# A change to a kernel

A Trainium2 kernel in Tile for eight cores. Each change is traced through the code before it is run; then its result is given, and at the end why.

## The inputs

From the reference program:

~~~python
kernel_name = 'mk_recurrent_d1_jaxref_r8_f9e0ab'
_drawn_inputs = setup_float32
def setup_float32(seed: int=0):
    np.random.seed(seed)
    _w = jnp.asarray
    def _L0_attn_setup():
        import jax, jax.numpy as jnp
        import numpy as np
        B, S, D, H = (2, 256, 128, 16)
        HD = D // H
        key = jax.random.key(0)
        ks = jax.random.split(key, 5)
        x = jax.random.normal(ks[0], (B, S, D), dtype=jnp.float32)
        qk_w = jax.random.normal(ks[1], (D, 2 * D), dtype=jnp.float32) * 0.02
        qk_b = jnp.zeros((2 * D,), dtype=jnp.float32)
        v_w = jax.random.normal(ks[2], (D, D), dtype=jnp.float32) * 0.02
        cproj_w = jax.random.normal(ks[3], (D, D), dtype=jnp.float32) * 0.02
        resid_gain = jnp.ones((1, H, 1, 1), dtype=jnp.float32)
        skip_gain = jnp.ones((1, H, 1, 1), dtype=jnp.float32)
        centre_gain = jnp.ones((1, H, 1, 1), dtype=jnp.float32)
        return {'x': x, 'qk_w': qk_w, 'qk_b': qk_b, 'v_w': v_w, 'cproj_w': cproj_w, 'resid_gain': resid_gain, 'skip_gain': skip_gain, 'centre_gain': centre_gain}
    _L0_attn_in = _L0_attn_setup()
    def _L0_ffn_setup():
        import jax, jax.numpy as jnp
        import numpy as np
        CAPACITY_FACTOR = 1.25
        key = jax.random.key(0)
        k1, k2, k3, k4 = jax.random.split(key, 4)
        B, S, D, E, H = (2, 256, 128, 16, 512)
        inputs = jax.random.normal(k1, (B, S, D), dtype=jnp.float32)
        gate_w = jax.random.normal(k2, (E, D), dtype=jnp.float32) / np.float32(np.sqrt(D))
        w1 = jax.random.normal(k3, (E, D, H), dtype=jnp.float32) / np.float32(np.sqrt(D))
        w2 = jax.random.normal(k4, (E, H, D), dtype=jnp.float32) / np.float32(np.sqrt(H))
        return {'inputs': inputs, 'gate_w': gate_w, 'w1': w1, 'w2': w2}
    _L0_ffn_in = _L0_ffn_setup()
    _d = {'L0_attn_x': _L0_attn_in['x'], 'L0_attn_qk_w': _L0_attn_in['qk_w'], 'L0_attn_qk_b': _L0_attn_in['qk_b'], 'L0_attn_v_w': _L0_attn_in['v_w'], 'L0_attn_cproj_w': _L0_attn_in['cproj_w'], 'L0_attn_resid_gain': _L0_attn_in['resid_gain'], 'L0_attn_skip_gain': _L0_attn_in['skip_gain'], 'L0_attn_centre_gain': _L0_attn_in['centre_gain'], 'L0_ffn_gate_w': _L0_ffn_in['gate_w'], 'L0_ffn_w1': _L0_ffn_in['w1'], 'L0_ffn_w2': _L0_ffn_in['w2']}
    _x0 = _d['L0_attn_x']
    _d['L0_attn_x'] = jax.random.normal(jax.random.fold_in(jax.random.key(0), 1), (4, 512, 128), dtype=_x0.dtype)
    del _x0
    return _d
def setup_float32(seed=0):
    import zlib
    import numpy as np
    out = dict(_drawn_inputs(seed))
    spreads = {'L0_attn_qk_b': (0.0, 0.8),
     'L0_attn_resid_gain': (1.0, 0.6),
     'L0_attn_skip_gain': (1.0, 0.6),
     'L0_attn_centre_gain': (1.0, 0.6)}
    factors = {'L0_attn_qk_w': 8.0,
     'L0_attn_v_w': 8.0,
     'L0_attn_cproj_w': 8.0,
     'L0_ffn_gate_w': 8.0,
     'L0_ffn_w1': 8.0,
     'L0_ffn_w2': 8.0}
    for name, (base, spread) in spreads.items():
        noise = np.random.default_rng([zlib.crc32(name.encode()), seed]).standard_normal(out[name].shape)
        drawn = base * np.exp(spread * noise) if base else spread * noise
        out[name] = jnp.asarray(drawn.astype(out[name].dtype))
    for name, factor in factors.items():
        out[name] = (out[name] * factor).astype(out[name].dtype)
    return out
def setup_inputs():
    return {k: jnp.asarray(v).astype(jnp.bfloat16) for k, v in setup_float32(0).items()}
~~~

## The kernel

This version passes the check below.

~~~python
import ml_dtypes
import numpy as np
import concourse.bass as bass
from concourse import mybir
AF = mybir.ActivationFunctionType
ALU = mybir.AluOpType
AX = mybir.AxisListType
BF = mybir.dt.bfloat16
FH = mybir.dt.float16
F32 = mybir.dt.float32
NPBF = ml_dtypes.bfloat16
SCALE = float(1.0 / np.sqrt(8.0))
NEG = -30000.0
CAP = 160
GROUPS = [list(range(8))]
def input_shard_spec():
    ex = ("core_a", "core_b", "hbm")
    return {
        "L0_attn_x": (("core_a", "core_b"), None, None),
        "L0_ffn_w1": (ex, None, None),
        "L0_ffn_w2": (ex, None, None),
    }
def _const_b2():
    linc = (np.arange(128)[:, None] <= np.arange(128)[None, :]).astype(float)
    onesu = np.tile((np.arange(32)[None, :] // 8 == np.arange(4)[:, None]).reshape(1, 128), (128, 1)).astype(float)
    row = np.arange(128)
    c8, e8 = row // 16, row % 16
    colf, ef = np.arange(256) // 16, np.arange(256) % 16
    tabs = []
    for ch in range(2):
        tabs.append(((ef[None, :] == e8[:, None]) & ((c8 + 8 * ch)[:, None] < colf[None, :])).astype(float))
    exph = np.zeros((128, 128))
    exph[:16] = (np.arange(128)[None, :] // 8 == np.arange(16)[:, None])
    ew = np.tile(16.0 - np.arange(16), (128, 1))
    return np.concatenate([onesu, linc, ew, exph, tabs[0], tabs[1]], axis=1).astype(NPBF)
def _const_f32():
    p = np.arange(128)
    um = np.stack([((p % 32) // 8 == u) for u in range(4)], 1).astype(np.float32)
    sl = np.zeros((128, 20), np.float32)
    for R in range(8):
        for e in range(2):
            sl[:, 2 * R + e] = 322 * R + 161 * e + 1 + p
    for j in range(4):
        R = 2 * j + p // 64
        e = (p % 64) // 32
        sl[:, 16 + j] = 322 * R + 161 * e + 129 + p % 32
    out = np.zeros((8, 128, 282), np.float32)
    j = np.arange(256)
    for R in range(8):
        out[R, :, 0:4] = um
        out[R, :, 4:24] = sl - 1288.0
        out[R, :, 24] = 2576.0 - 322 * R
        out[R, :, 25] = 322 * R - 1288.0
        out[R, :, 26:282] = 1.0 / (4 * (j // 2) + 2 * (R % 2) + j % 2 + 1.0)
    return out
def _const_half():
    out = np.zeros((2, 128, 64 + 256 + 64))
    k = np.arange(128)[:, None]
    c = np.arange(64)[None, :]
    for r in range(2):
        ok = k <= 4 * (c // 2) + 2 * r + c % 2
        out[r, :, 0:64] = np.where(ok, 0.0, NEG)
        out[r, :, 64:128] = ok
        out[r, :, 128:320] = 1.0
        for t in range(2):
            out[r, :, 320 + 32 * t:352 + 32 * t] = (k == 4 * np.arange(32)[None, :] + 2 * r + t)
    return out.astype(NPBF)
def _slot_row():
    s = np.arange(320)
    return np.tile(161 * (s // 160) + s % 160 + 1, (128, 1)).astype(np.float16)
def kernel(tc, ins, outs):
    nc = tc.nc
    V, S, G, T = nc.vector, nc.scalar, nc.gpsimd, nc.tensor
    ET = mybir.EngineType
    x, out = ins["L0_attn_x"], outs[0]
    tab_b2 = nc.inline_tensor(_const_b2(), name="tab_btwo")
    tab_f = nc.inline_tensor(_const_f32(), name="tab_f")
    tab_h = nc.inline_tensor(_const_half(), name="tab_h")
    tab_i = nc.inline_tensor(_slot_row(), name="tab_i")
    with (
        tc.sbuf_pool(name="sb", bufs=1) as sb,
        tc.sbuf_pool(name="pp", bufs=6) as pp,
        tc.psum_pool(name="psc", bufs=2) as psc,
        tc.psum_pool(name="pac", bufs=1) as pac,
        tc.psum_pool(name="pg", bufs=3) as pg,
        tc.manual_schedule(engines={ET.PE, ET.Activation, ET.DVE, ET.SP}),
    ):
        def gps(shape, dt=F32):
            return pg.tile(shape, dt, name="g", tag="g")
        def tt(name, shape, dt=F32):
            return sb.tile(shape, dt, name=name)
        xb = tt("xb", [128, 4, 128], BF)
        nc.sync.dma_start(out=xb[:], in_=x[0].rearrange("(j p) d -> p j d", p=128))
        gw = tt("gw", [16, 128], BF)
        nc.scalar.dma_start(out=gw[:], in_=ins["L0_ffn_gate_w"][:, :])
        qkw = tt("qkw", [128, 256], BF)
        nc.sync.dma_start(out=qkw[:], in_=ins["L0_attn_qk_w"][:, :])
        cc2 = tt("cc2", [128, 912], BF)
        nc.sync.dma_start(out=cc2[:, 0:400], in_=tab_b2[:, 0:400])
        qbr = tt("qbr", [1, 128], BF)
        nc.sync.dma_start(out=qbr[:], in_=ins["L0_attn_qk_b"][0:128].rearrange("(o f) -> o f", o=1))
        w1 = tt("w1", [128, 2, 512], BF)
        nc.sync.dma_start(out=w1[:], in_=ins["L0_ffn_w1"][:].rearrange("e d h -> d e h"))
        nc.sync.dma_start(out=cc2[:, 400:912], in_=tab_b2[:, 400:912])
        w2 = tt("w2", [128, 2, 4, 128], BF)
        nc.sync.dma_start(out=w2[:], in_=ins["L0_ffn_w2"][:].rearrange("e (p c) d -> p e c d", c=4))
        pid_sp = nc.sync.partition_id()
        cf = tt("cf", [128, 282])
        nc.sync.dma_start(out=cf[:], in_=tab_f[bass.ds(pid_sp, 1)].rearrange("o p f -> (o p) f"))
        ch = tt("ch", [128, 384], BF)
        nc.sync.dma_start(out=ch[:], in_=tab_h[bass.ds(pid_sp % 2, 1)].rearrange("o p f -> (o p) f"))
        vw = tt("vw", [128, 128], BF)
        nc.sync.dma_start(out=vw[:], in_=ins["L0_attn_v_w"][:, :])
        ci = tt("ci", [128, 320], FH)
        nc.sync.dma_start(out=ci[:], in_=tab_i[:, :])
        cp = tt("cp", [128, 128], BF)
        nc.sync.dma_start(out=cp[:], in_=ins["L0_attn_cproj_w"][:, :])
        gains = tt("gains", [16, 3], BF)
        with nc.allow_non_contiguous_dma(reason="16 gains"):
            for i, n in enumerate(["resid", "skip", "centre"]):
                nc.sync.dma_start(out=gains[:, i:i + 1], in_=ins[f"L0_attn_{n}_gain"][0, :, 0, :])
        xq = tt("xq", [128, 2, 128], BF)
        nc.sync.dma_start(
            out=xq[:],
            in_=x[0].rearrange("(m r t) d -> m r t d", r=2, t=2)[:, bass.ds(pid_sp % 2, 1), :, :].rearrange("m r t d -> m (r t) d"),
        )
        onesu, linc, ew = cc2[:, 0:128], cc2[:, 128:256], cc2[:, 256:272]
        exph = cc2[0:16, 272:400]
        ttab = [cc2[:, 400:656], cc2[:, 656:912]]
        maskneg, mu = ch[:, 0:64], ch[:, 64:320]
        sel = ch[:, 320:384]
        slid, crr2, cadd, rq = cf[:, 4:24], cf[:, 24:25], cf[:, 25:26], cf[:, 26:282]
        dum = tt("dum", [128, 512], BF)
        V.memset(dum[:], 0.0)
        warm = tt("warm", [128, 2], F32)
        V.memset(warm[:], 0.0)
        S.activation(warm[:, 1:2], warm[:, 0:1], AF.Exp)
        dps = psc.tile([128, 2, 512], F32, name="sc")
        def heat(n):
            for _ in range(n):
                T.matmul(dps[:, 0, :], lhsT=dum[:, 0:128], rhs=dum[:], start=True, stop=True, skip_group_check=True)
        onesb = tt("onesb", [128, 128], BF)
        V.memset(onesb[:], 1.0)
        identt = tt("identt", [128, 128], BF)
        G.affine_select(identt[:], onesb[:], pattern=[[-1, 128]], compare_op=ALU.is_equal, fill=0.0, base=0, channel_multiplier=1)
        ident = identt[:]
        pid_v = nc.vector.partition_id()
        r_v = pid_v % 2
        b_v = pid_v // 2
        vp = tt("vp", [128, 16, 160], BF)
        V.memset(vp[:], 0.0)
        heat(5)
        xt_ps = gps([128, 512], BF)
        for j in range(4):
            T.transpose(xt_ps[:, 128 * j:128 * j + 128], xb[:, j, :], ident)
        gwt_ps = gps([128, 16], BF)
        T.transpose(gwt_ps[:], gw[:], ident[0:16, 0:16])
        gwt = tt("gwt", [128, 16], BF)
        S.activation(gwt[:], gwt_ps[:], AF.Copy)
        xt = tt("xt", [128, 512], BF)
        S.activation(xt[:], xt_ps[:], AF.Copy)
        st = tt("st", [128, 4, 6])
        mv = tt("mv", [128, 4, 2])
        for j in range(4):
            V.bn_stats(st[:, j, :], xb[:, j, :])
        sg_ps = gps([128, 16])
        T.matmul(sg_ps[:], lhsT=onesb[:], rhs=gwt[:], start=True, stop=True)
        heat(1)
        lg = gps([128, 4, 16])
        for j in range(4):
            T.matmul(lg[:, j, :], lhsT=xt[:, 128 * j:128 * j + 128], rhs=gwt[:], start=True, stop=True)
        heat(6)
        for j in range(4):
            V.bn_aggr(mv[:, j, :], st[:, j, :])
        mus = tt("mus", [128, 4, 16])
        lgc, lmax, lz = tt("lgc", [128, 4, 16]), tt("lmax", [128, 4]), tt("lz", [128, 4, 16])
        eqw, val = tt("eqw", [128, 4, 16], BF), tt("val", [128, 4], BF)
        ve, rs, ya, yb, nmr = tt("ve", [128, 4]), tt("rs", [128, 4]), tt("ya", [128, 4]), tt("yb", [128, 4]), tt("nmr", [128, 4])
        V.tensor_scalar(ve[:], mv[:, :, 1], 1e-5, None, op0=ALU.add)
        V.tensor_scalar(rs[:].bitcast(mybir.dt.int32), ve[:].bitcast(mybir.dt.int32), -0.5, float(0x5F3759DF), op0=ALU.mult, op1=ALU.add)
        V.tensor_tensor(
            mus[:], sg_ps[:].unsqueeze(1).to_broadcast([128, 4, 16]), mv[:, :, 0:1].to_broadcast([128, 4, 16]), op=ALU.mult,
        )
        V.scalar_tensor_tensor(ya[:], rs[:], -0.5, rs[:], op0=ALU.mult, op1=ALU.mult)
        V.tensor_tensor(lgc[:], lg[:], mus[:], op=ALU.subtract)
        V.tensor_tensor(yb[:], ya[:], ve[:], op=ALU.mult)
        V.tensor_reduce(lmax[:], lgc[:], axis=AX.X, op=ALU.max)
        V.scalar_tensor_tensor(rs[:], yb[:], 1.5, rs[:], op0=ALU.add, op1=ALU.mult)
        V.tensor_tensor(lz[:], lgc[:], lmax[:].unsqueeze(2).to_broadcast([128, 4, 16]), op=ALU.subtract)
        V.scalar_tensor_tensor(eqw[:], lz[:], 0.0, ew.unsqueeze(1).to_broadcast([128, 4, 16]), op0=ALU.is_ge, op1=ALU.mult)
        V.scalar_tensor_tensor(ya[:], rs[:], -0.5, rs[:], op0=ALU.mult, op1=ALU.mult)
        V.tensor_reduce(val[:], eqw[:], axis=AX.X, op=ALU.max)
        V.tensor_tensor(yb[:], ya[:], ve[:], op=ALU.mult)
        V.scalar_tensor_tensor(rs[:], yb[:], 1.5, rs[:], op0=ALU.add, op1=ALU.mult)
        vall = tt("vall", [128, 8, 4], BF)
        with tc.collective(replica_groups=GROUPS, shared_outs=[vall[:]], sems=1, stream="a") as cc:
            inc = cc.remote_dma_broadcast_einops(vall[:], val[:], remote_sem=cc.sems[0], repeat="R p f -> S p R f")
            cc.wait_inc(cc.sems[0], inc, acquire=[vall[:]])
        V.scalar_tensor_tensor(nmr[:], mv[:, :, 0], -1.0, rs[:], op0=ALU.mult, op1=ALU.mult)
        xn = tt("xn", [128, 4, 128], BF)
        for j in range(3):
            V.tensor_scalar(xn[:, j, :], xb[:, j, :], mv[:, j, 0:1], rs[:, j:j + 1], op0=ALU.subtract, op1=ALU.mult)
        S.activation(xn[:, 3, :], xb[:, 3, :], AF.Identity, bias=nmr[:, 3:4], scale=rs[:, 3:4])
        qw4 = tt("qw4", [128, 4, 4, 32], BF)
        bq4 = tt("bq4", [1, 4, 4, 32], BF)
        um4 = onesu.rearrange("p (u c) -> p u c", u=4).unsqueeze(2)
        G.tensor_tensor(
            qw4[:], qkw[:, 0:128].rearrange("p (g c) -> p g c", g=4).unsqueeze(1).to_broadcast([128, 4, 4, 32]),
            um4.to_broadcast([128, 4, 4, 32]), op=ALU.mult,
        )
        G.tensor_tensor(
            bq4[:], qbr[:].rearrange("p (g c) -> p g c", g=4).unsqueeze(1).to_broadcast([1, 4, 4, 32]),
            um4[0:1].to_broadcast([1, 4, 4, 32]), op=ALU.mult,
        )
        mine = tt("mine", [128, 2, 128], BF)
        V.tensor_copy(mine[:], xn[:, bass.ds(r_v * 2, 2), :])
        xall = tt("xall", [128, 8, 256], BF)
        with tc.collective(replica_groups=GROUPS, shared_outs=[xall[:]], sems=1, stream="b") as cc:
            inc = cc.remote_dma_broadcast_einops(xall[:], mine[:].rearrange("p a b -> p (a b)"), remote_sem=cc.sems[0], repeat="R p f -> S p R f")
            cc.wait_inc(cc.sems[0], inc, acquire=[xall[:]])
        xnu_ps = gps([128, 512], BF)
        xnt_ps = gps([128, 512], BF)
        k_ps = gps([128, 128])
        qa_ps = psc.tile([128, 2, 512], F32, name="sc")[:, 0, :]
        qb_ps = pac.tile([128, 512], F32, name="acc")
        def qdst(u):
            return (qa_ps if u % 2 else qb_ps)[:, 256 * (u // 2):256 * (u // 2) + 256]
        for u in (0, 2, 1, 3):
            T.matmul(qdst(u), lhsT=bq4[:, u].rearrange("p g c -> p (g c)"), rhs=onesb[0:1, :].unsqueeze(1).to_broadcast([1, 2, 128]), start=(u < 2), stop=False, skip_group_check=True)
        T.transpose(xnt_ps[:, 0:128], xn[:, 0, :], ident)
        xnt = tt("xnt", [128, 512], BF)
        S.activation(xnt[:, 0:128], xnt_ps[:, 0:128], AF.Copy)
        for j in range(4):
            T.transpose(xnu_ps[:, 128 * j:128 * j + 128], xn[:, j, :], ident)
        T.matmul(k_ps[:], lhsT=qkw[:, 128:256], rhs=xnt[:, 0:128], start=True, stop=True)
        kt = tt("kt", [128, 512], BF)
        S.activation(kt[:, 0:128], k_ps[:], AF.Copy)
        m16 = tt("m16", [128, 16, 16], BF)
        V.tensor_tensor(
            m16[:].rearrange("p (b k) e -> p b k e", b=4),
            vall[:].rearrange("p (b r) k -> p b r k", r=2)[:, :, 0, :].unsqueeze(3).to_broadcast([128, 4, 4, 16]),
            ew.unsqueeze(1).unsqueeze(1).to_broadcast([128, 4, 4, 16]), op=ALU.is_equal,
        )
        m16f = m16[:].rearrange("p c e -> p (c e)")
        xqt = tt("xqt", [128, 128, 2], BF)
        V.tensor_copy(xqt[:], xnu_ps[:].rearrange("p (m r t) -> p m r t", r=2, t=2)[:, :, bass.ds(r_v, 1), :].rearrange("p m r t -> p m (r t)"))
        xqt2 = xqt[:].rearrange("p m t -> p (m t)")
        tot_ps = dps[:, 1, 0:2]
        for c in range(2):
            T.matmul(tot_ps[:, c:c + 1], lhsT=m16f[:, 128 * c:128 * c + 128], rhs=onesb[:, 0:1], start=True, stop=True)
        tots = tt("tots", [128, 2], BF)
        V.tensor_copy(tots[:], tot_ps)
        for u in (0, 2, 1, 3):
            T.matmul(qdst(u), lhsT=qw4[:, u].rearrange("p g c -> p (g c)"), rhs=xqt2, start=False, stop=True, skip_group_check=True)
        cnt = gps([128, 256])
        T.matmul(cnt[:], lhsT=linc, rhs=m16f, start=True, stop=False)
        for c in range(2):
            T.matmul(cnt[:], lhsT=tots[:, c:c + 1].to_broadcast([128, 128]), rhs=ttab[c], start=False, stop=(c == 1))
        for j in range(1, 4):
            T.transpose(xnt_ps[:, 128 * j:128 * j + 128], xn[:, j, :], ident)
        gbase = tt("gbase", [128, 16])
        V.tensor_scalar(
            gbase[:].rearrange("p (b k) -> p b k", b=4), vall[:].rearrange("p (b r) k -> p b r k", r=2)[:, :, 0, :],
            -161.0, crr2, op0=ALU.mult, op1=ALU.add,
        )
        qm = tt("qm", [128, 2, 2, 256], BF)
        V.tensor_copy(qm[:, :, 0, :], qb_ps[:].rearrange("p (v w) -> p v w", v=2))
        S.activation(qm[:, :, 1, :], qa_ps.rearrange("p (v w) -> p v w", v=2), AF.Copy)
        S.activation(xnt[:, 128:512], xnt_ps[:, 128:512], AF.Copy)
        prod = tt("prod", [128, 16, 16])
        V.tensor_tensor(prod[:], cnt[:].rearrange("p (c e) -> p c e", c=16), m16[:], op=ALU.mult)
        loc = tt("loc", [128, 16])
        V.tensor_reduce(loc[:], prod[:], axis=AX.X, op=ALU.add)
        gt, gsl = tt("gt", [128, 16]), tt("gsl", [128, 16])
        V.tensor_tensor(gt[:], loc[:], gbase[:], op=ALU.add)
        V.scalar_tensor_tensor(gsl[:], loc[:], CAP + 0.5, gt[:], op0=ALU.is_le, op1=ALU.mult)
        chunks = []
        for kb, us in ((0, 2), (1, 2), (2, 4), (3, 4)):
            for v in range(4 // us):
                for a in range(2):
                    chunks.append((a, kb, list(range(us * v, us * v + us))))
        live = {}
        qmu = qm[:].rearrange("p v w c -> p (v w) c")
        def scores(i):
            a, kb, us = chunks[i]
            n, w = len(us), 256 - 64 * kb
            sc = psc.tile([128, 2, 512], F32, name="sc")
            for gi in range(2):
                g = 2 * a + gi
                T.matmul(
                    sc[:, gi, 0:n * w], lhsT=kt[32 * g:32 * g + 32, 128 * kb:128 * kb + 128],
                    rhs=qmu[32 * g:32 * g + 32, us[0]:us[0] + n, 64 * kb:256], start=True, stop=False, skip_group_check=True,
                )
            for gi in range(2):
                T.matmul(
                    sc[:, gi, 0:n * w].rearrange("p (u w) -> p u w", u=n)[:, :, 0:64], lhsT=ident,
                    rhs=maskneg.unsqueeze(1).to_broadcast([128, n, 64]), start=False, stop=True, skip_group_check=True,
                )
            live[i] = sc
        def expo(i):
            a, kb, us = chunks[i]
            ncol = len(us) * (256 - 64 * kb)
            sc = live[i]
            pt = pp.tile([128, 2, 512], BF, name="pt")
            S.activation(pt[:, :, 0:ncol], sc[:, :, 0:ncol], AF.Exp, scale=SCALE)
            live[i] = pt
        vpf = vp[:].rearrange("p h c -> p (h c)")
        def pv(i):
            _, kb, us = chunks[2 * i]
            w = 256 - 64 * kb
            pts = [live.pop(2 * i), live.pop(2 * i + 1)]
            for n, u in enumerate(us):
                for kind in range(2):
                    for g in range(4):
                        o = (kb * 4 + g) * 160 + 32 * u
                        T.matmul(
                            acc[32 * g:32 * g + 32, 256 * kind + 64 * kb:256 * kind + 256],
                            lhsT=(vpf[:, o:o + 32] if kind == 0 else onesu[:, 32 * u:32 * u + 32]),
                            rhs=pts[g // 2][:, g % 2, n * w:n * w + w],
                            start=(kind == 0 and u == 0 and kb == 0), stop=(u == 3 and kb == 3), skip_group_check=True,
                        )
        oh = tt("oh", [128, 16, 320], BF)
        def hot(c):
            eng = G if c in (5, 10, 15) else V
            eng.tensor_scalar(oh[:, c, :], ci[:], gsl[:, c:c + 1], None, op0=ALU.is_equal)
        def disp(c):
            T.matmul(xd_ps[:], lhsT=xall[:, c // 2, 128 * (c % 2):128 * (c % 2) + 128], rhs=oh[:, c, :], start=(c == 0), stop=(c == 15))
        oht = tt("oht", [128, 20, 256], BF)
        def hott(c):
            eng = G if c in (3, 7, 11, 15, 19) else V
            eng.tensor_scalar(oht[:, c, :], gr[:], slid[:, c:c + 1], None, op0=ALU.is_equal)
        ht = tt("ht", [128, 2, 4, 160], BF)
        def ffn1(e, half, eng):
            h_ps = gps([128, 2, 160])
            for k in range(2):
                T.matmul(h_ps[:, k, :], lhsT=w1[:, e, 2 * half + k::4], rhs=xd[:, 160 * e:160 * e + 160], start=True, stop=True)
            dst = ht[:, e, 2 * half:2 * half + 2, :]
            if eng is V:
                V.tensor_scalar(dst, h_ps[:], 0.0, None, op0=ALU.max)
            else:
                S.activation(dst, h_ps[:], AF.Relu)
        scores(0)
        expo(0)
        scores(1)
        k2_ps = pac.tile([128, 512], F32, name="acc")
        T.matmul(k2_ps[:, 0:384], lhsT=qkw[:, 128:256], rhs=xnt[:, 128:512], start=True, stop=True)
        S.activation(kt[:, 128:512], k2_ps[:, 0:384], AF.Copy)
        v_ps = gps([128, 512])
        for j in range(4):
            T.matmul(v_ps[:, 128 * j:128 * j + 128], lhsT=xnt[:, 128 * j:128 * j + 128], rhs=vw[:], start=True, stop=True)
        for c in range(16):
            hot(c)
        gso = tt("gso", [128, 4], FH)
        V.tensor_scalar(gso[:], gsl[:].rearrange("p (b k) -> p b k", b=4)[:, bass.ds(b_v, 1), :].rearrange("p b k -> p (b k)"), cadd, None, op0=ALU.add)
        V.tensor_tensor(lz[:], lz[:], rs[:].unsqueeze(2).to_broadcast([128, 4, 16]), op=ALU.mult)
        xd_ps = gps([128, 320])
        expo(1)
        S.activation(
            vp[:].rearrange("p h (u c) -> p h u c", u=4)[:, :, :, 0:8],
            v_ps[:].rearrange("p (h u e) -> p h u e", u=4, e=8), AF.Copy,
        )
        vn = tt("vn", [128, 4, 16, 8], BF)
        G.tensor_copy(vn[:].rearrange("p j (g u) e -> p (j g) u e", u=4), vp[:].rearrange("p h (u c) -> p h u c", u=4)[:, :, :, 0:8])
        acc = pac.tile([128, 512], F32, name="acc")
        scores(2)
        for c in range(0, 4):
            disp(c)
        expo(2)
        scores(3)
        for c in range(4, 9):
            disp(c)
        expo(3)
        for c in range(9, 12):
            disp(c)
        scores(4)
        for c in range(12, 16):
            disp(c)
        gr_ps = gps([128, 2, 128])
        for kb in range(4):
            T.matmul(
                gr_ps[:, :, 32 * kb:32 * kb + 32], lhsT=gso[:, kb:kb + 1].to_broadcast([128, 128]),
                rhs=sel.rearrange("p (t m) -> p t m", t=2), start=(kb == 0), stop=True, skip_group_check=True,
            )
        expo(4)
        le = tt("le", [128, 4, 16])
        S.activation(le[:], lz[:], AF.Exp)
        gr = tt("gr", [128, 256], FH)
        xd = tt("xd", [128, 320], BF)
        V.tensor_copy(xd[:], xd_ps[:])
        V.tensor_copy(gr[:], gr_ps[:].rearrange("p t m -> p (t m)"))
        pv(0)
        scores(5)
        for c in (3, 7, 11, 15, 19):
            hott(c)
        ffn1(0, 0, V)
        ffn1(0, 1, S)
        expo(5)
        scores(6)
        ffn1(1, 0, V)
        ffn1(1, 1, V)
        eo = tt("eo", [128, 384], BF)
        eos = [tt("eoa", [128, 8, 128], BF), tt("eob", [128, 8, 128], BF), tt("eoc", [64, 8, 128], BF)]
        expo(6)
        with tc.collective(replica_groups=GROUPS, shared_outs=[e[:] for e in eos], sems=3, stream="c") as cc:
            for e in range(2):
                eo_ps = gps([128, 128])
                for c in range(4):
                    T.matmul(eo_ps[:], lhsT=ht[:, e, c, 0:128], rhs=w2[:, e, c, :], start=(c == 0), stop=(c == 3))
                V.tensor_copy(eo[:, 128 * e:128 * e + 128], eo_ps[:])
                cc.remote_dma_broadcast_einops(eos[e][:], eo[:, 128 * e:128 * e + 128], remote_sem=cc.sems[e], repeat="R p f -> S p R f")
                if e == 0:
                    scores(7)
            et_ps = gps([64, 128])
            for c in range(4):
                for e in range(2):
                    T.matmul(et_ps[32 * e:32 * e + 32, :], lhsT=ht[:, e, c, 128:160], rhs=w2[:, e, c, :], start=(c == 0), stop=(c == 3), skip_group_check=True)
            V.tensor_copy(eo[0:64, 256:384], et_ps[:])
            cc.remote_dma_broadcast_einops(eos[2][:], eo[0:64, 256:384], remote_sem=cc.sems[2], repeat="R p f -> S p R f")
            for e in range(3):
                cc.wait_inc(cc.sems[e], 16, acquire=[eos[e][:]])
        expo(7)
        pv(1)
        hott(0)
        hott(1)
        hott(2)
        hott(4)
        psum_ = tt("psum_", [128, 4])
        V.tensor_reduce(psum_[:], le[:], axis=AX.X, op=ALU.add)
        pn = tt("pn", [128, 4])
        hott(5)
        V.reciprocal(pn[:], psum_[:])
        p2 = tt("p2", [128, 4, 2], BF)
        hott(6)
        V.tensor_copy(p2[:, :, 0], pn[:])
        hott(8)
        V.tensor_tensor(p2[:, :, 1], pn[:], p2[:, :, 0], op=ALU.subtract)
        scores(8)
        expo(8)
        pv(2)
        scores(9)
        pq_ps = gps([128, 2, 2])
        for t in range(2):
            for kb in range(4):
                T.matmul(pq_ps[32 * kb:32 * kb + 32, t, :], lhsT=sel[:, 32 * t:32 * t + 32], rhs=p2[:, kb, :], start=True, stop=True)
        gn_ps = gps([128, 3])
        T.matmul(gn_ps[:], lhsT=exph, rhs=gains[:], start=True, stop=True)
        for c in (9, 10):
            hott(c)
        ph = tt("ph", [128, 2])
        V.tensor_reduce(ph[:], pq_ps[:], axis=AX.X, op=ALU.add)
        gn = tt("gn", [128, 3])
        V.tensor_copy(gn[:], gn_ps[:])
        V.tensor_scalar(ph[:], ph[:], 0.5, None, op0=ALU.mult)
        cprg = tt("cprg", [128, 128], BF)
        V.tensor_scalar(cprg[:], cp[:], gn[:, 0:1], None, op0=ALU.mult)
        expo(9)
        uv_ps = gps([128, 256])
        for kb in range(4):
            T.matmul(
                uv_ps[:, 64 * kb:256], lhsT=vn[:, kb].rearrange("p h e -> p (h e)"),
                rhs=mu[:, 0:256 - 64 * kb], start=(kb == 0), stop=(kb == 3), skip_group_check=True,
            )
        vq_ps = gps([128, 256])
        T.matmul(vq_ps[:], lhsT=vw[:], rhs=xqt2, start=True, stop=True)
        scores(10)
        pv(3)
        uv = tt("uv", [128, 256])
        V.scalar_tensor_tensor(uv[:], uv_ps[:], gn[:, 2:3], rq, op0=ALU.mult, op1=ALU.mult)
        for c in (12, 13):
            hott(c)
        bs = tt("bs", [128, 128, 2], BF)
        V.scalar_tensor_tensor(bs[:].rearrange("p m t -> p (m t)"), vq_ps[:], gn[:, 1:2], uv[:], op0=ALU.mult, op1=ALU.subtract)
        for c in (14, 16, 17, 18):
            hott(c)
        expo(10)
        rsum = tt("rsum", [128, 256])
        at = tt("at", [128, 128, 2], BF)
        atf = at[:].rearrange("p m t -> p (m t)")
        def normal(lo, hi):
            V.reciprocal(rsum[:, lo:hi], acc[:, 256 + lo:256 + hi])
            V.tensor_tensor(atf[:, lo:hi], acc[:, lo:hi], rsum[:, lo:hi], op=ALU.mult)
        normal(0, 128)
        gq_ps = gps([128, 2, 128])
        et = tt("et", [128, 4, 128], BF)
        def comb(c):
            rhs = eos[c % 2][:, c // 2, :] if c < 16 else et[:, c - 16, :]
            for t in range(2):
                T.matmul(gq_ps[:, t, :], lhsT=oht[:, c, 128 * t:128 * t + 128], rhs=rhs, start=(c == 0 and t == 0), stop=(c == 19), skip_group_check=True)
        scores(11)
        expo(11)
        for c in range(0, 16, 2):
            comb(c)
        pv(4)
        for c in range(1, 16, 2):
            comb(c)
        ev = eos[2][:].rearrange("p (j r) f -> p j r f", r=2)
        V.tensor_copy(et[0:64, :, :], ev[:, :, 0, :])
        V.tensor_copy(et[64:128, :, :], ev[:, :, 1, :])
        normal(128, 192)
        for c in range(16, 20):
            comb(c)
        s_ps = gps([128, 2, 128])
        for t in range(2):
            T.matmul(s_ps[:, t, :], lhsT=bs[:, :, t], rhs=cp[:], start=(t == 0), stop=False, skip_group_check=True)
        pv(5)
        normal(192, 256)
        th = tt("th", [128, 2, 128])
        wg = tt("wg", [128, 2, 128])
        for t in range(2):
            S.activation(th[:, t, :], gq_ps[:, t, :], AF.Tanh, scale=ph[:, t:t + 1])
        V.scalar_tensor_tensor(wg[:], th[:], 1.0, gq_ps[:], op0=ALU.add, op1=ALU.mult)
        y = tt("y", [128, 2, 128])
        fin = tt("fin", [128, 256], BF)
        for t in range(2):
            T.matmul(s_ps[:, t, :], lhsT=at[:, :, t], rhs=cprg[:], start=False, stop=True, skip_group_check=True)
        for t in range(2):
            V.scalar_tensor_tensor(y[:, t, :], s_ps[:, t, :], ph[:, t:t + 1], wg[:, t, :], op0=ALU.mult, op1=ALU.mult)
        V.tensor_tensor(fin[:], y[:].rearrange("p a b -> p (a b)"), xq[:].rearrange("p a b -> p (a b)"), op=ALU.add)
        fall = sb.tile([128, 8, 256], BF, name="fall")
        with tc.collective(replica_groups=GROUPS, shared_outs=[fall[:]], sems=2, stream="d") as cc:
            for h in range(2):
                hs = slice(64 * h, 64 * h + 64)
                cc.remote_dma_broadcast_einops(fall[hs], fin[hs], remote_sem=cc.sems[h], repeat="R p f -> S p R f")
            for h in range(2):
                hs = slice(64 * h, 64 * h + 64)
                cc.wait_inc(cc.sems[h], 16, acquire=[fall[hs]])
                (nc.sync if h == 0 else nc.scalar).dma_start(
                    out=out[:].rearrange("b (m r t) d -> m b r (t d)", r=2, t=2)[hs],
                    in_=fall[hs].rearrange("p (b r) f -> p b r f", r=2),
                )
~~~

## The check

Each version is built for the chip and then run in the instruction-level simulator with its race detector on. The run must end, and the outputs must be finite and agree with the reference within bounds. A version can fail by a data race, a semaphore race, a deadlock, NaN or inf, wrong values, a read of memory that it has not written, or a refusal by the build. The simulator fills memory that was never written with NaN and refuses most reads of bytes that still belong to an earlier tile. Tile gives a tile its slot at its first write; tiles of one tag take their slots in the order in which the code first writes them, while other ready work may be reordered; a deadlock over slots is found when the kernel is built.

## Change 1, to the kernel above

~~~diff
--- before.py
+++ after.py
@@ -11,7 +11,9 @@
 NPBF = ml_dtypes.bfloat16
 SCALE = float(1.0 / np.sqrt(8.0))
 NEG = -30000.0
+FAR = -1e30
 CAP = 160
+BOUND = 70.0
 GROUPS = [list(range(8))]
 def input_shard_spec():
     ex = ("core_a", "core_b", "hbm")
@@ -32,7 +34,8 @@
     exph = np.zeros((128, 128))
     exph[:16] = (np.arange(128)[None, :] // 8 == np.arange(16)[:, None])
     ew = np.tile(16.0 - np.arange(16), (128, 1))
-    return np.concatenate([onesu, linc, ew, exph, tabs[0], tabs[1]], axis=1).astype(NPBF)
+    hind = (np.arange(128)[:, None] // 8 == np.arange(32)[None, :]).astype(float)
+    return np.concatenate([onesu, linc, ew, exph, tabs[0], tabs[1], hind], axis=1).astype(NPBF)
 def _const_f32():
     p = np.arange(128)
     um = np.stack([((p % 32) // 8 == u) for u in range(4)], 1).astype(np.float32)
@@ -95,13 +98,13 @@
         nc.scalar.dma_start(out=gw[:], in_=ins["L0_ffn_gate_w"][:, :])
         qkw = tt("qkw", [128, 256], BF)
         nc.sync.dma_start(out=qkw[:], in_=ins["L0_attn_qk_w"][:, :])
-        cc2 = tt("cc2", [128, 912], BF)
+        cc2 = tt("cc2", [128, 944], BF)
         nc.sync.dma_start(out=cc2[:, 0:400], in_=tab_b2[:, 0:400])
         qbr = tt("qbr", [1, 128], BF)
         nc.sync.dma_start(out=qbr[:], in_=ins["L0_attn_qk_b"][0:128].rearrange("(o f) -> o f", o=1))
         w1 = tt("w1", [128, 2, 512], BF)
         nc.sync.dma_start(out=w1[:], in_=ins["L0_ffn_w1"][:].rearrange("e d h -> d e h"))
-        nc.sync.dma_start(out=cc2[:, 400:912], in_=tab_b2[:, 400:912])
+        nc.sync.dma_start(out=cc2[:, 400:944], in_=tab_b2[:, 400:944])
         w2 = tt("w2", [128, 2, 4, 128], BF)
         nc.sync.dma_start(out=w2[:], in_=ins["L0_ffn_w2"][:].rearrange("e (p c) d -> p e c d", c=4))
         pid_sp = nc.sync.partition_id()
@@ -126,6 +129,7 @@
         )
         onesu, linc, ew = cc2[:, 0:128], cc2[:, 128:256], cc2[:, 256:272]
         exph = cc2[0:16, 272:400]
+        hind = cc2[:, 912:944]
         ttab = [cc2[:, 400:656], cc2[:, 656:912]]
         maskneg, mu = ch[:, 0:64], ch[:, 64:320]
         sel = ch[:, 320:384]
@@ -420,6 +424,10 @@
                 cc.wait_inc(cc.sems[e], 16, acquire=[eos[e][:]])
         expo(7)
         pv(1)
+        qsq = tt("qsq", [128, 4, 256], BF)
+        ksq = tt("ksq", [128, 512], BF)
+        G.tensor_tensor(qsq[:], qmu, qmu, op=ALU.mult)
+        G.tensor_tensor(ksq[:], kt[:], kt[:], op=ALU.mult)
         hott(0)
         hott(1)
         hott(2)
@@ -454,6 +462,21 @@
         cprg = tt("cprg", [128, 128], BF)
         V.tensor_scalar(cprg[:], cp[:], gn[:, 0:1], None, op0=ALU.mult)
         expo(9)
+        sq_ps = gps([64, 512])
+        for h in range(2):
+            for u in range(2):
+                T.matmul(sq_ps[0:32, 256 * h:256 * h + 256], lhsT=hind, rhs=qsq[:, 2 * h + u, :], start=(u == 0), stop=(u == 1), skip_group_check=True)
+        T.matmul(sq_ps[32:64, :], lhsT=hind, rhs=ksq[:], start=True, stop=True, skip_group_check=True)
+        sqm = tt("sqm", [64, 1], BF)
+        V.tensor_reduce(sqm[:], sq_ps[:], axis=AX.X, op=ALU.max)
+        sqt_ps = gps([1, 64], BF)
+        T.transpose(sqt_ps[:], sqm[:], ident[0:64, 0:64])
+        sqr, sqp = tt("sqr", [1, 64]), tt("sqp", [1, 32])
+        V.tensor_copy(sqr[:], sqt_ps[:])
+        V.tensor_tensor(sqp[:], sqr[:, 0:32], sqr[:, 32:64], op=ALU.mult)
+        sqx, safe = tt("sqx", [1, 1]), tt("safe", [1, 1], mybir.dt.int32)
+        V.tensor_reduce(sqx[:], sqp[:], axis=AX.X, op=ALU.max)
+        V.tensor_scalar(safe[:], sqx[:], BOUND * BOUND / (SCALE * SCALE), None, op0=ALU.is_le)
         uv_ps = gps([128, 256])
         for kb in range(4):
             T.matmul(
@@ -480,6 +503,39 @@
             V.reciprocal(rsum[:, lo:hi], acc[:, 256 + lo:256 + hi])
             V.tensor_tensor(atf[:, lo:hi], acc[:, lo:hi], rsum[:, lo:hi], op=ALU.mult)
         normal(0, 128)
+        def exact_attention():
+            fm = sb.tile([128, 2, 128], BF, name="fm")
+            V.memset(fm[:], 0.0)
+            V.memset(fm[:, 1, 0:64], FAR)
+            V.tensor_scalar(fm[:, 0, 0:64], maskneg, FAR / NEG, None, op0=ALU.mult)
+            V.tensor_scalar(fm[:, 1, 64:128], maskneg, FAR / NEG, None, op0=ALU.mult)
+            nm, sm = sb.tile([128, 32], F32, name="nm"), sb.tile([128, 32], F32, name="sm")
+            for Q in range(2):
+                nkb = 2 * Q + 2
+                for u in range(4):
+                    for g in range(4):
+                        i = 16 * Q + 4 * u + g
+                        fs = psc.tile([128, 2, 512], F32, name="sc")
+                        T.matmul(fs[:, 0, 0:128 * nkb], lhsT=qmu[32 * g:32 * g + 32, u, 128 * Q:128 * Q + 128], rhs=kt[32 * g:32 * g + 32, 0:128 * nkb], start=True, stop=False, skip_group_check=True)
+                        for d in range(2):
+                            T.matmul(fs[:, 0, 256 * Q + 128 * d:256 * Q + 128 * d + 128], lhsT=fm[:, d, :], rhs=ident, start=False, stop=True, skip_group_check=True)
+                        V.tensor_reduce(nm[:, i:i + 1], fs[:, 0, 0:128 * nkb], axis=AX.X, op=ALU.max)
+                        V.tensor_scalar(nm[:, i:i + 1], nm[:, i:i + 1], -SCALE, None, op0=ALU.mult)
+                        pf = pp.tile([128, 2, 512], BF, name="pt")
+                        S.activation(pf[:, 0, 0:128 * nkb], fs[:, 0, 0:128 * nkb], AF.Exp, scale=SCALE, bias=nm[:, i:i + 1], accum_out=sm[:, i:i + 1])
+                        V.reciprocal(sm[:, i:i + 1], sm[:, i:i + 1])
+                        V.tensor_scalar(pf[:, 0, 0:128 * nkb], pf[:, 0, 0:128 * nkb], sm[:, i:i + 1], None, op0=ALU.mult)
+                        ft = gps([128, 512], BF)
+                        for kb in range(nkb):
+                            T.transpose(ft[:, 128 * kb:128 * kb + 128], pf[:, 0, 128 * kb:128 * kb + 128], ident)
+                        V.tensor_copy(pf[:, 1, 0:128 * nkb], ft[:, 0:128 * nkb])
+                        for kb in range(nkb):
+                            o = (kb * 4 + g) * 160 + 32 * u
+                            T.matmul(
+                                acc[32 * g:32 * g + 32, 128 * Q:128 * Q + 128], lhsT=vpf[:, o:o + 32], rhs=pf[:, 1, 128 * kb:128 * kb + 128],
+                                start=(Q == 0 and u == 0 and kb == 0), stop=(u == 3 and kb == nkb - 1), skip_group_check=True,
+                            )
+            V.tensor_copy(atf, acc[:, 0:256])
         gq_ps = gps([128, 2, 128])
         et = tt("et", [128, 4, 128], BF)
         def comb(c):
@@ -504,6 +560,9 @@
             T.matmul(s_ps[:, t, :], lhsT=bs[:, :, t], rhs=cp[:], start=(t == 0), stop=False, skip_group_check=True)
         pv(5)
         normal(192, 256)
+        is_safe = nc.values_load(safe[0:1, 0:1], engines=(ET.PE, ET.Activation, ET.DVE), min_val=0, max_val=1)
+        with tc.If(is_safe == 0):
+            exact_attention()
         th = tt("th", [128, 2, 128])
         wg = tt("wg", [128, 2, 128])
         for t in range(2):
~~~

### Trace

1. The hunks, in order.
 - New constants `FAR`, `BOUND`.
 - `_const_b2` gains `hind`, 32 columns.
 - `cc2` grows from 912 to 944 columns, and its second load becomes `400:944`.
 - `hind = cc2[:, 912:944]` is a new view.
 - After `pv(1)`: tiles `qsq` and `ksq`, and two GpSimd multiplies.
 - After `expo(9)`: PSUM tiles `sq_ps` and `sqt_ps` of tag `g`, small tiles `sqm, sqr, sqp, sqx, safe`.
 - After `normal(0, 128)`: the body `exact_attention`, touching tags `sc`, `pt`, `g`, the bank of `acc`, and `atf`.
 - After `normal(192, 256)`: `values_load` and `tc.If`.

2. Table width. The concatenation is 128+128+16+128+256+256 = 912, then 32, so 944. The loads `0:400` and `400:944` together write every column, and `hind` reads 912 to 943. The view `ttab[1]` still ends at 912.

3. GpSimd squares. `qmu` is `[128,4,256]`, matching `qsq`; `kt` is `[128,512]`, matching `ksq`. All operands are in SBUF, so the ban on GpSimd in PSUM is not touched. `qm` was filled by one VectorE and one ScalarE copy over both halves. `kt[:, 0:128]` and `kt[:, 128:512]` were both written earlier. Both are closed by ordinary tile dependencies on named tiles.

4. `sq_ps = gps([64, 512])` is 2048 bytes per partition, exactly one bank. Could a later `start` destroy an earlier sum? For h=0, u=0 clears the bits of quadrant 0 and writes columns 0..255; u=1 adds. For h=1, u=0 clears the bits again, but the Trainium skill's PSUM page says only bits are cleared and data stays. The h=0 sum is already complete, and h=1, u=1 adds onto columns 256..511, whose bits were just set. The key matmul writes partitions 32..63, another quadrant. All 64×512 elements are written before `V.tensor_reduce(sqm[:], ...)`.

5. Are the values what the bound needs? `qmu[:, u]` is nonzero only where `(p % 32)//8 == u`, and `hind` sums p//8, giving heads 0..15 with columns 16..31 zero. Each head's query norm appears in the h half holding its u, and zeros elsewhere cannot raise a maximum. Row 32+head holds the key norm. The maximum is written in bf16; `val` in this kernel is likewise a bf16 maximum, and a maximum accumulates nothing.

6. Transpose. `sqm` is `[64,1]`, the identity `[64,64]`, the output `[1,64]` bf16. The Trainium skill's PSUM page warns about odd counts and stepped outputs of a 2-byte transpose; here there are 64 unit-step elements from an aligned start, so each lands in place. `sqr` is converted by VectorE, which can read bf16 from PSUM. Both inputs of `sqp` start at partition 0. `safe` is a 0/1 result written as int32, matching the register load's type.

7. Slots of tag `g`, three in all. The order is now `et_ps, pq_ps, gn_ps, sq_ps, sqt_ps, uv_ps, vq_ps, gq_ps, s_ps`, then `ft`. `sq_ps` needs `et_ps` gone: its copy into `eo` stands earlier. `sqt_ps` needs `pq_ps` gone: the `ph` reduce stands earlier on VectorE. `uv_ps` needs the copy to `gn`, earlier. `vq_ps` needs the `sqm` reduce, which waits only on the `sq_ps` matmuls. TensorE waits for VectorE before its transpose, and that VectorE reduce depends on no later TensorE instruction. No cycle arises.

8. Inside the branch, `gq_ps` and `s_ps` remain live, since Tanh and the final matmuls use them afterwards. Is one slot enough for 32 tiles `ft`? Each is written by transposes and read by one copy, `V.tensor_copy(pf[:, 1, ...], ft...)`, before the next `ft`. The third slot belongs to `uv_ps` or `vq_ps`, released by `uv` and `bs` on VectorE before the If. The `sc` slots are free after `expo(10)` and `expo(11)`. The `pt` pool has six slots, and `pv(5)` has consumed the last pairs. This closes on counted slots.

9. Shapes in the body. Q=0: two key blocks, 256 columns; Q=1: four, 512 columns, one bank. Mask columns are 0 and 128 for Q=0, 256 and 384 for Q=1. `fm` is fully cleared by memset before partial writes. First trip i=0, a middle trip i=16 and the last i=31 all index inside the 32 columns of `nm` and `sm`. For `acc`, the start at Q=0, u=0, kb=0 clears each quadrant's bits once; Q=1 columns then find clear bits and overwrite, later ones add. The row-tiled K=32 matmul and the K=128 mask matmul share row groups, so they are not disjoint row tiles running side by side. `V.tensor_copy(atf, acc[:, 0:256])` matches `[128,256]`.

10. Is the branch taken? The query weights have standard deviation 0.16, so a component has about 0.16·√128 = 1.8, plus bias of spread 0.8. A squared 8-element norm averages near 31, with maxima around 100 to 150; keys average near 26, with maxima around 90 to 130. The product, 9000 to 20000, stays below 4900·8 = 39200. The branch is most likely skipped, and if taken it computes a normalised softmax anyway.

11. Engines of the branch. The body uses only TensorE, ScalarE and VectorE, the same three in `values_load`. No GpSimd or DMA stands inside. Collective "c" is waited on before, and "d" opens after. `acc` and `at` are tracked tiles, so the reads by `normal` and the later matmuls on `at` are ordered. How the builder matches semaphores around a skipped branch under manual scheduling is not printed; Tile generates those waits itself.

12. Space. New SBUF is about 2048+1024+64+512+256 bytes per partition plus small tiles; growth is small. PSUM remains 4+1+3 = 8 banks.

13. Weighing. No fault was found in written bytes, accumulation bits, slots or operands. The riskiest new access is `ft` taking the sole free `g` slot while `gq_ps` and `s_ps` are held; it closes with the copy out of `ft` each trip. The remaining doubt lies in conditional scheduling. The forecast is a pass.

Verdict before the run: it passes the check (chance of passing: 75 in 100).

### Result

The version deadlocked.

~~~text
concourse.bass_interp.DeadlockException: Deadlock detected!
Tile g_787 (needed by I-769, BassTileConditionalBlock from kernel.py::564) is waiting for a slot of tag 'g' (without tag= or offset=, a tile's tag is its name) of pool 'pg' (bufs=3); only 2 of that tag's slots are held (by g_635, g_720), but this control-flow block can't start until as many are free as its body uses.
If the tiles on a line above must be live at the same time, raise bufs= for their tag or give some of them another tag.
Core 0, ins I-1356, InstActivation from kernel.py::569 deadlocked waiting for instruction I-769, BassTileConditionalBlock from kernel.py::564 to start in instruction I-1356
Core 0, ins I-1357, InstActivation from kernel.py::569 deadlocked waiting for instruction I-1356, InstActivation from kernel.py::569 to start in instruction I-1357
Core 0, ins I-1358, InstTensorScalarPtr from kernel.py::570 deadlocked waiting for instruction I-1356, InstActivation from kernel.py::569 to complete in instruction I-1358
Core 0, ins I-1358, InstTensorScalarPtr from kernel.py::570 deadlocked waiting for instruction I-1357, InstActivation from kernel.py::569 to complete in instruction I-1358
Core 0, ins I-1358, InstTensorScalarPtr from kernel.py::570 deadlocked waiting for instruction I-769, BassTileConditionalBlock from kernel.py::564 to start in instruction I-1358
Core 0, ins I-1361, InstMatmult from kernel.py::574 deadlocked waiting for instruction I-1353, InstTensorCopy from kernel.py::538 to complete in instruction I-1361
Core 0, ins I-1361, InstMatmult from kernel.py::574 deadlocked waiting for instruction I-769, BassTileConditionalBlock from kernel.py::564 to start in instruction I-1361
Core 0, ins I-1362, InstMatmult from kernel.py::574 deadlocked waiting for instruction I-1353, InstTensorCopy from kernel.py::538 to complete in instruction I-1362
[cut]
~~~

## Trying a fix

The message says that conditional block I-769 cannot start: tag `g` has bufs=3, g_635 and g_720 hold two slots, and the block waits until as many slots are free as its body uses. By the code, the holders are likely `gq_ps`, read by Tanh afterwards, and `s_ps`, finished by matmuls afterwards. Step 8 took one free slot as enough because each `ft` is copied out before the next. But `ft = gps([128, 512], BF)` stands in the loops, so the body creates 32 tiles and likely claims all three slots. The holders' last readers follow the block, a cycle. A repair must leave the body needing one slot: one `ft`, created before the loops. More bufs would exceed 8 PSUM banks. `fs` and `pf` rotate alike, but their earlier holders have already been read.

~~~diff
--- before.py
+++ after.py
@@ -511,4 +511,5 @@
             V.tensor_scalar(fm[:, 1, 64:128], maskneg, FAR / NEG, None, op0=ALU.mult)
             nm, sm = sb.tile([128, 32], F32, name="nm"), sb.tile([128, 32], F32, name="sm")
+            ft = gps([128, 512], BF)
             for Q in range(2):
                 nkb = 2 * Q + 2
@@ -526,5 +527,4 @@
                         V.reciprocal(sm[:, i:i + 1], sm[:, i:i + 1])
                         V.tensor_scalar(pf[:, 0, 0:128 * nkb], pf[:, 0, 0:128 * nkb], sm[:, i:i + 1], None, op0=ALU.mult)
-                        ft = gps([128, 512], BF)
                         for kb in range(nkb):
                             T.transpose(ft[:, 128 * kb:128 * kb + 128], pf[:, 0, 128 * kb:128 * kb + 128], ident)
~~~

With a single `ft` the body uses one slot of `g`, and one is free beside the two held. Each trip's transposes overwrite `ft` after the previous `V.tensor_copy` has read it, an order that Tile derives from accesses to one tile, and each trip writes every column it copies. PSUM stays at 8 banks. The remaining risk is the block's claim on `sc` and `pt`, or a fault in the conditional that the deadlock hid. A pass is expected. Chance of passing: 80 in 100.

The patched version passed the check.

The run confirms that the block starts, and the version passes, once its body holds a single `ft`; the patched version was not run on a chip. It does not show how many slots the 32 tiles claimed, and the branch is most likely skipped on these inputs. The patch cures the fault and gives up rotating `ft` between trips. One slot is the most that the body may need, not what a repair must leave it needing: a body that takes no slot of `g` meets the rule as well. The unused second bank of `fs` has room for `ft`.

## Why change 1 failed

The rule is the message's own: a control-flow block "can't start until as many are free as its body uses". One free slot of `g` did not meet the demand of 32 tiles created in the body; the run after the patch shows that it meets the demand of one. Before the change there was no conditional block, so each tile of `g` took its slot by itself, once an earlier holder's last reader was done.

On a chip. The build stops while the instructions are being ordered, so no program exists and nothing reaches a chip.

The trace in hindsight. Step 8 went wrong. It found the place and counted the free slot correctly, but it closed with "read by one copy", as if reuse from trip to trip were all that counts, as in straight code. An If is scheduled as one discrete unit and needs its slots before it starts, and the step did not test its claim against that.

The printed code showed the danger: a `gps` call inside the loops of the body, and two of three `g` slots held by tiles whose remaining uses stand after the block. The tags `sc` and `pt` have no holder that is read after the branch, so all their slots can come free first, and the patched version passes with both still rotating.

Step 13 repeated the error by closing `ft` with the copy. Step 7's "No cycle arises" holds only up to the branch. The counts of steps 2, 4, 9 and 12 stand.

To carry over. When a conditional block allocates tiles from a pool tag and uses no tile of that tag from outside, count the slots of that tag held by tiles whose last use comes after the block, and require the slots that the body uses to be free at entry. That number is not the number of tiles created: in the patched version the body creates 32 tiles each of `sc`, with two slots, and `pt`, with six, and passes. Reuse from trip to trip inside the body does not by itself show that one free slot is enough.
